# A change to a kernel

A Trainium2 kernel in raw Bass. Each change is traced through the code before it is run; then its result is given, and at the end why.

## The inputs

From the reference program:

~~~python
kernel_name = 'mk_flamingo_gated_d1_seqx_r4_b92c81'
~~~

The reference program's inputs, by name, type and shape:

~~~text
x: float32 [2, 1024, 256]
ctx_1024: float32 [2, 77, 256]
g_xattn: float32 [1]
g_ffn: float32 [1]
L0_xattn_ln_gamma: float32 [256]
L0_xattn_ln_beta: float32 [256]
L0_xattn_w_q: float32 [256, 1024]
L0_xattn_w_kv: float32 [256, 2048]
L0_xattn_w_out: float32 [1024, 256]
L0_xattn_b_out: float32 [256]
L0_xattn_gate: float32 [1]
L0_ffn_clip_x: float32 [1]
L0_ffn_clip_down: float32 [1]
L0_ffn_w_gate: float32 [704, 256]
L0_ffn_w_up: float32 [704, 256]
L0_ffn_w_down: float32 [256, 704]
~~~

## The kernel

This version passes the check below. Parts that the changes do not touch are left out, as marked.

~~~python
import concourse.bass as bass
from concourse import mybir
from contextlib import ExitStack
import numpy as np
def flamingo_gated_cross_attention_then_quantised_ffn(
    nc: bass.Bass,
    x_in: bass.AP,
    ctx_in: bass.AP,
    g_xattn: bass.AP,
    g_ffn: bass.AP,
    ln_gamma: bass.AP,
    ln_beta: bass.AP,
    w_q: bass.AP,
    w_kv: bass.AP,
    w_out: bass.AP,
    b_out: bass.AP,
    gate: bass.AP,
    clip_x: bass.AP,
    clip_down: bass.AP,
    w_gate: bass.AP,
    w_up: bass.AP,
    w_down: bass.AP,
    y_out: bass.AP,
):
    fp32, fp16, bf16 = mybir.dt.float32, mybir.dt.float16, mybir.dt.bfloat16
    ALU = mybir.AluOpType
    ACT = mybir.ActivationFunctionType
    AX = mybir.AxisListType
    P = 128
    B, S, D = x_in.shape
    KEYS = ctx_in.shape[1]
    INNER = w_q.shape[1]
    DH = 64
    H = INNER // DH
    PAIRS = H // 2
    SCALE = float(DH) ** -0.5
    FF = w_gate.shape[0]
    KD = D // P
    TILES = B * S // P
    BT = S // P
    HK = H * KEYS
    EPS = 1e-5
    QMAX = 127.0
    MAGIC = 1.5 * 2.0 ** 23
    HB = [6, 5, 5]
    H0 = [0, 6, 11]
    NB3 = 3
    JB = -(-HK // P)
    JLAST = HK - (JB - 1) * P + 1
    PTB = [4, 4, JB - 8]
    FB = FF // P
    FR = FF - FB * P
    assert FR * 2 == P and JLAST <= P
    ctx = ExitStack()
    with ctx:
        def sb(name, shape, dt):
            return ctx.enter_context(nc.sbuf_tensor(name, shape, dt))
        def sem(name):
            return ctx.enter_context(nc.semaphore(name))
        banks = [ctx.enter_context(nc.psum_tensor(f"bank{i}", [P, 512], fp32)) for i in range(8)]
# ... lines 61 to 66 left out
        M = M_room[:, :].rearrange("p (a i b h k) -> p a i b h k", a=2, i=KD, b=B, h=H)
        VW = sb("VW", [P, B, JB, 2, D], fp16)
        Ssb = sb("Ssb", [P, 2, JB * P], fp32)
        PT = sb("PT", [P, 2, 2, JB, P], fp16)
# ... lines 71 to 105 left out
        UNITS = 2 * (2 * FB + 1)
# ... lines 107 to 109 left out
        PREP = 3 * KD * INNER + 2 * PAIRS * D + 2 * PAIRS * B * KEYS + KD * B * KEYS + 4 * 512
        area = sb("area", [P, max(words + 2 * FB * 256 + 2 * 256, PREP)], fp32)
        at = [0]
        def carve(n):
            a = area[:, at[0]:at[0] + n]
            at[0] += n
            return a
# ... lines 117 to 125 left out
        VWT = area[:, 0:KD * B * (HK + 1)].rearrange("p (i b n) -> p i b n", i=KD, b=B)
# ... lines 127 to 177 left out
        s_exp = sem("exp_ready3")
        s_sum = sem("sum_ready")
        s_rsum = sem("rsum_ready")
        s_norm = sem("probs_ready3")
        s_pt = sem("probsT_ready3")
        s_hi = sem("probsT_hi3")
        s_lo = sem("probsT_lo3")
        s_pv = sem("attn_ready")
        s_x2 = sem("x2_ready")
        s_bn = sem("ln2_bn")
        s_mv = sem("ln2_mv")
        s_mvc = sem("ln2_mv_kept")
        s_xc = sem("xc_ready")
        s_am = sem("amax_ready")
        s_wr = sem("w_block_rounded")
        s_wi = sem("w_block_integers")
        s_wt = sem("w_block_transposed")
        s_we = sem("w_block_placed")
        s_wfix = sem("w_rest_placed")
        s_drow = sem("dscale_row_in_psum")
        s_drow_sb = sem("dscale_row_ready")
        s_ve2 = sem("ln2_var_eps")
        s_root2 = sem("ln2_root")
        s_rstd2 = sem("ln2_rstd")
        s_xm = sem("x_scale_step")
        s_colx = sem("xmax_column")
        s_rowx = sem("xmax_row_in_psum")
        s_onex = sem("xmax_one")
        s_allx = sem("xmax_all")
        s_xmul = sem("x_multipliers_ready")
        s_gus = sem("gate_up_scales_ready")
        s_xr = [sem(f"x_rounded{g}") for g in range(4)]
        s_xcl = sem("x_clipped")
        s_xq = sem("x_integers")
        s_xqp = sem("xqT_in_psum")
        s_xqT = sem("xqT_ready")
        s_g = sem("gate_in_psum")
        s_u = sem("up_in_psum")
        s_silu = sem("silu_ready")
        s_up = sem("up_copied")
        s_h = sem("h_by_dve")
        s_hp = sem("h_by_pool")
        s_hm = sem("h_max_ready")
        s_colh = sem("hmax_column")
        s_rowh = sem("hmax_row_in_psum")
        s_oneh = sem("hmax_one")
        s_allh = sem("hmax_all")
        s_hs = sem("h_scale_step")
        s_hinv = sem("h_scale_ready")
        s_orow = sem("out_row_ready")
        s_hr = sem("h_rounded")
        s_hc = sem("h_clipped")
        s_hq = sem("h_integers")
        s_dn = sem("down_ready")
        s_ot = sem("out_scaled")
        s_y = sem("y_ready")
        s_ylast = sem("y_last_ready")
        s_store = [sem(f"y_stored{a}") for a in range(4)]
        KJ = [(0, 3), (3, 6), (6, 8)]
        MJ = [slice(a + e, min(a + 6, H), 2) for a in range(0, H, 6) for e in range(2)]
        J_CTX = 0
        J_K = 1
        J_COL = J_K + len(KJ)
        J_WQ = J_COL + 1
        J_M = J_WQ + 4
        J_X0 = J_M + KD * len(MJ)
        J_V = J_X0 + KD
        J_X1 = J_V + len(KJ)
        J_X2 = J_X1 + KD
        J_VT = J_X2 + KD
        J_X3 = J_VT + KD * len(MJ)
        J_VW = J_X3 + KD
        JOBS = J_VW + B * JB // 2
        J_X = [J_X0, J_X1, J_X2, J_X3]
        bank_of = [n % 8 for n in range(J_X0)] + [3 + n % 5 for n in range(J_VW - J_X0)]\
            + [3 + (3 + n) % 5 for n in range(JOBS - J_VW)]
        def bank(n):
            return banks[bank_of[n]]
        def reads(n):
            return bank_of[:n + 1].count(bank_of[n])
        PER_HEAD = [(q + e, i) for q in range(0, len(MJ), 2) for i in range(KD) for e in range(2)]
        small_in = [g_xattn, gate, g_ffn, clip_x, clip_down]
        def permuted(n, hs):
            return bank(n)[:, 0:len(range(H)[hs]) * B * KEYS].rearrange("p (h b k) -> p b h k", b=B, k=KEYS)
        PIECES = [[(0, 1), (1, 3), (3, 5)], [(0, 3), (3, 5)], [(0, 3), (3, 5)], [(0, 3), (3, 5)]]
        def unit(n):
            half, q = divmod(n, 2 * FB + 1)
            return half, min(q // 2, FB), q % 2
        def h_dst(n):
            half, f, a = unit(n)
            if f == FB:
                return h_rest[:, 512 * half:512 * half + 512]
            return h_sb[:, f, 1024 * half + 512 * a:1024 * half + 512 * a + 512]
        def pieces():
            out = []
            for cnk in range(4):
                for a, z in PIECES[cnk]:
                    out.append((h_sb[:, a:z, 512 * cnk:512 * cnk + 512], hq[:, cnk % 2, a:z, :], 512 * (z - a)))
                if cnk % 2 == 0:
                    half = cnk // 2
                    out.append((h_rest[:, 512 * half:512 * half + 512], hq_rest[:, half, :], 512))
            return out
        PIECES_BY = [4, 6, 9, 11]
        SECOND = 6
        block = ctx.enter_context(nc.Block())
        @block.sync
        def _(sp):
            x_v = x_in.rearrange("b (t p) d -> p (b t) d", p=P)
            kv_v = w_kv.rearrange("(i p) n -> p i n", p=P)
            def load_x(g):
                sp.dma_start(x_sb[:, 4 * g:4 * g + 4, :], x_v[:, 4 * g:4 * g + 4, :]).then_inc(s_x[g], 16)
            sp.dma_start(ctx_sb, ctx_in.rearrange("b k d -> k b d")).then_inc(s_ctx, 16)
            for q, (a, z) in enumerate(((0, KJ[0][1]), (KJ[0][1], PAIRS))):
                sp.dma_start(wk_sb[:, :, P * a:P * z], kv_v[:, :, P * a:P * z]).then_inc(s_wk[q], 16)
            sp.dma_start(wq_sb, w_q.rearrange("(i p) n -> p i n", p=P)).then_inc(s_wq, 16)
            load_x(0)
            for n, a in enumerate((ln_gamma, ln_beta, b_out)):
                sp.dma_start(rows[KD * n:KD * n + KD, :], a.rearrange("(i p) -> i p", p=P)).then_inc(s_rows, 16)
            sp.dma_start(wv_sb, kv_v[:, :, INNER:2 * INNER]).then_inc(s_wv, 16)
            load_x(1)
            sp.dma_start(wo_sb, w_out.rearrange("(r p) n -> p r n", p=P)).then_inc(s_wo, 16)
            for n, a in enumerate(small_in):
                sp.dma_start(small[:, n:n + 1], a.rearrange("(a n) -> a n", a=1).to_broadcast([P, 1]))\
                    .then_inc(s_small, 16)
            load_x(2)
            load_x(3)
            for n, w in enumerate((w_gate, w_up)):
                sp.dma_start(wf[:, 0:FB, n, :], w[0:FB * P, :].rearrange("(f p) n -> p f n", p=P)).then_inc(s_wf, 16)
                for half in range(2):
                    sp.dma_start(wf[FR * half:FR * half + FR, FB, n, :], w[FB * P:FF, :]).then_inc(s_wf, 16)
            d_v = w_down.rearrange("(i p) n -> p i n", p=P)
            sp.dma_start(wdf[:, :, 0:FF], d_v).then_inc(s_wd, 16)
            sp.dma_start(wdf[:, :, FF:FF + FR], d_v[:, :, FB * P:FF]).then_inc(s_wd, 16)
            y_v = y_out.rearrange("b (t p) d -> p (b t) d", p=P)
            for g in range(3):
                sp.wait_ge(s_y, 2 * (g + 1))
                sp.dma_start(y_v[:, 4 * g:4 * g + 4, :], y_sb[:, g % 2, :, :]).then_inc(s_store[g], 16)
            for q, s in enumerate((s_y, s_ylast)):
                sp.wait_ge(s, 7 if q == 0 else 1)
                sp.dma_start(y_v[:, 12 + 2 * q:14 + 2 * q, :], y_sb[:, 1, 2 * q:2 * q + 2, :]).then_inc(s_store[3], 16)
            for g in range(4):
                sp.wait_ge(s_store[g], 32 if g == 3 else 16)
        @block.gpsimd
        def _(pool):
            pool.memset(ident[:, :], 0.0).then_inc(s_ident, 1)
            pool.wait_ge(s_ident, 1)
            pool.affine_select(out=ident[:, :], in_=ident[:, :], compare_op=ALU.not_equal, fill=1.0,
                               base=0, pattern=[[-1, P]], channel_multiplier=1).then_inc(s_ident, 1)
            pool.wait_ge(s_ident, 2)
            pool.tensor_copy(ident16[:, :], ident[:, :]).then_inc(s_ident, 1)
            pool.memset(ones_row[:, :], 1.0).then_inc(s_const, 1)
            pool.memset(negmagic[:, :], -MAGIC).then_inc(s_const, 1)
            pool.memset(magic[:, :], MAGIC).then_inc(s_const, 1)
            pool.memset(Ssb[:, :, HK:HK + 1], 1.0).then_inc(s_const, 1)
            pool.memset(Ssb[:, :, HK + 1:JB * P], 0.0).then_inc(s_const, 1)
            def low(g):
                for i in range(KD):
                    q = KD * g + i
                    dst = xnT[:, :, i, 512 * g:512 * g + 512]
                    pool.wait_ge(s_xhi, q + 1)
                    pool.tensor_tensor(dst[:, 1, :], xt[:, q % 4, :], dst[:, 0, :], ALU.subtract).then_inc(s_xlo, 1)
            def view(a, par, c):
                return a[:, par, H0[c] * KEYS:(H0[c] + HB[c]) * KEYS].rearrange("p (h k) -> p h k", k=KEYS)
            def wide(a, par, c):
                return a[:, par, H0[c]:H0[c] + HB[c]].unsqueeze(2).to_broadcast([P, HB[c], KEYS])
            def normalise(i, par, parts=range(NB3)):
                pool.wait_ge(s_rsum, i + 1)
                for c in parts:
                    v = view(Ssb, par, c)
                    pool.tensor_tensor(v, v, wide(rs, par, c), ALU.mult).then_inc(s_norm, 1)
            def shift(i, par):
                for c in range(NB3):
                    v = view(Ssb, par, c)
                    pool.wait_ge(s_max, 3 * i + c + 1)
                    pool.tensor_tensor(v, v, wide(mx, par, c), ALU.subtract).then_inc(s_sub, 1)
            low(0)
            shift(0, 0)
            low(1)
            normalise(0, 0)
            low(2)
            shift(1, 1)
            low(3)
            with pool.Fori(1, TILES // 2) as pair:
                i = pool.snap(pair * 2)
                for u in range(2):
                    normalise(i + (u - 1), 1 - u)
                    shift(i + u, u)
            normalise(TILES - 1, 1, range(NB3 - 1))
            pool.wait_ge(s_we, FB + 1)
            gu = wT[:, :, 0:2 * KD, :]
            pool.tensor_copy(gu[:, FB + 1, :, FR:P], gu[:, FB, :, FR:P]).then_inc(s_wfix, 1)
            pool.memset(gu[:, FB + 1, :, 0:FR], 0.0).then_inc(s_wfix, 1)
            pool.wait_ge(s_wfix, 1)
            pool.memset(gu[:, FB, :, FR:P], 0.0).then_inc(s_wfix, 1)
            pool.wait_ge(s_xmul, 1)
            for g in (2, 3):
                for t in range(4 * g, 4 * g + 4):
                    ins = pool.tensor_scalar(xc[:, t, :], xc[:, t, :], xmul[:, t:t + 1], MAGIC, ALU.mult, ALU.add)
                ins.then_inc(s_xr[g], 1)
            for n in range(1, UNITS, 2):
                pool.wait_ge(s_up, n // 2 + 1)
                pool.tensor_tensor(h_dst(n), silu[:, n % 3, :], up_sb[:, n // 2 % 2, :], ALU.mult).then_inc(s_hp, 1)
            for n in range(TILES // 2 - 1):
                pool.wait_ge(s_ot, n + 1)
                if n >= 4 and n % 2 == 0:
                    pool.wait_ge(s_store[n // 2 - 2], 16)
                pool.tensor_tensor(y_sb[:, (n // 2) % 2, 2 * (n % 2):2 * (n % 2) + 2, :], otmp[:, n % 2, :, :],
                                   x_sb[:, 2 * n:2 * n + 2, :], ALU.add).then_inc(s_y, 1)
        @block.scalar
        def _(act):
            act.preload_act_table(ACT.Sqrt)
            def read(n, out, in_, func=ACT.Copy, **kw):
                act.wait_ge(s_job, n + 1)
                return act.activation(out, in_, func, **kw)
            def done(n, ins):
                ins.then_inc(s_read[bank_of[n]], 1)
            def projected(j0, dst, scale, qs):
                for q in qs:
                    a, z = KJ[q]
                    n = j0 + q
                    done(n, read(n, dst[:, a:z, :].rearrange("p r n -> p (r n)"),
                                 bank(n)[:, 0:(z - a) * B * KEYS], scale=scale))
            def affine(g):
                for i in range(KD):
                    q = KD * g + i
                    if q >= 4:
                        act.wait_ge(s_xlo, q - 3)
                    n = J_X[g] + i
                    done(n, read(n, xt[:, q % 4, :], bank(n)[:, :], ACT.Identity, scale=cols[:, i:i + 1],
                                 bias=cols[:, KD + i:KD + i + 1]))
            def part(par, c):
                return Ssb[:, par, H0[c] * KEYS:(H0[c] + HB[c]) * KEYS]
            def hi(t, par, first=False):
                for c in range(NB3):
                    act.wait_ge(s_pt, 3 * t + c + 1)
                    if c == 0 and not first:
                        act.wait_ge(s_pv, t - 1)
                    act.activation(PT[:, par, 0, 4 * c:4 * c + PTB[c], :].rearrange("p j t -> p (j t)"),
                                   banks[3 + c][:, 0:PTB[c] * P], ACT.Copy).then_inc(s_hi, 1)
            def copies(i, par, first=False):
                for c in range(NB3):
                    act.wait_ge(s_scores, 3 * i + c + 1)
                    if c == 0 and not first:
                        act.wait_ge(s_pt, 3 * (i - 1))
                    act.activation(part(par, c), banks[c][:, 0:HB[c] * KEYS], ACT.Copy).then_inc(s_copied, 1)
            def exps(i, par, also=None):
                for c in range(NB3):
                    if also is not None and c == NB3 - 1:
                        act.wait_ge(s_wt, also + 1)
                    act.wait_ge(s_sub, 3 * i + c + 1)
                    act.activation(part(par, c), part(par, c), ACT.Exp).then_inc(s_exp, 1)
            def roots(g):
                act.wait_ge(s_ve1, g + 1)
                act.activation(root[:, 0, 4 * g:4 * g + 4], var_e[:, 0, 4 * g:4 * g + 4], ACT.Sqrt).then_inc(s_root1, 1)
            def folded(qs):
                for q in qs:
                    n = J_VW + q
                    b, j = divmod(2 * q, JB)
                    src = bank(n)[:, :].rearrange("p (j n) -> p j n", j=2)
                    if j + 2 < JB:
                        read(n, VW[:, b, j:j + 2, 0, :], src).then_inc(s_vwhi, 1)
                    else:
                        read(n, VW[:, b, j, 0, :], src[:, 0, :])
                        act.activation(VW[0:JLAST, b, j + 1, 0, :], src[0:JLAST, 1, :], ACT.Copy).then_inc(s_vwhi, 1)
            done(J_CTX, read(J_CTX, ctxT.rearrange("p i n -> p (i n)"), bank(J_CTX)[:, 0:KD * B * KEYS]))
            projected(J_K, kT, SCALE, range(3))
            for q in range(4):
                n = J_WQ + q
                if q == 0:
                    done(J_COL, read(J_COL, cols[:, :], bank(J_COL)[:, 0:3 * KD]))
                done(n, read(n, wqT[:, 2 * q:2 * q + 2, :].rearrange("p r n -> p (r n)"), bank(n)[:, :]))
            for k, (q, i) in enumerate(PER_HEAD):
                if k == 2:
                    roots(0)
                n = J_M + k
                read(n, M[:, 0, i, :, MJ[q], :], permuted(n, MJ[q])).then_inc(s_Mhi, 1)
            act.wait_ge(s_read[bank_of[J_COL]], reads(J_COL))
            affine(0)
            projected(J_V, vT, 1.0, range(2))
            roots(1)
            projected(J_V, vT, 1.0, [2])
            copies(0, 0, True)
            roots(2)
            roots(3)
            act.wait_ge(s_small, 16 * len(small_in))
            act.activation(sc[:, 0:3], small[:, 0:3], ACT.Tanh).then_inc(s_gate, 1)
            act.activation(sc[:, 3:5], small[:, 3:5], ACT.Exp, scale=-1.0).then_inc(s_gate, 1)
            affine(1)
            exps(0, 0)
            copies(1, 1, True)
            for b in range(B):
                act.activation(VWT[:, :, b, HK], cols[:, 2 * KD:3 * KD], ACT.Copy).then_inc(s_bcol, 1)
            affine(2)
            for k, (q, i) in enumerate(PER_HEAD):
                if k == 8:
                    exps(1, 1)
                n = J_VT + k
                dst = VWT[:, i, :, 0:HK].rearrange("p b (h k) -> p b h k", k=KEYS)[:, :, MJ[q], :]
                done(n, read(n, dst, permuted(n, MJ[q])))
            affine(3)
            hi(0, 0, True)
            copies(2, 0)
            folded(range(0, 5))
            exps(2, 0)
            folded(range(5, B * JB // 2))
            hi(1, 1, True)
            copies(3, 1)
            exps(3, 1)
            act.wait_ge(s_wready, 1)
            with act.Fori(2, TILES // 2) as pair:
                i = act.snap(pair * 2)
                f = act.snap(pair - 2)
                hi(i - 2, 0)
                copies(i, 0)
                exps(i, 0)
                for n in range(2):
                    src = wf[:, bass.ds(f, 1), n, :].rearrange("p f n -> p (f n)")
                    act.activation(w_round[:, KD * n:KD * n + KD, :].rearrange("p i n -> p (i n)"), src, ACT.Identity,
                                   scale=winv[:, bass.ds(f, 1), n], bias=magic[:, 0:1])
                for n in range(KD):
                    ins = act.activation(w_round[:, 2 * KD + n, :], wdf[:, n, bass.ds(f * P, P)], ACT.Identity,
                                         scale=dinv[:, n:n + 1], bias=magic[:, 0:1])
                ins.then_inc(s_wr, 1)
                hi(i - 1, 1)
                act.wait_ge(s_wr, f + 1)
                act.activation(w_int[:, :, :], w_round[:, :, :], ACT.Identity, bias=negmagic[:, 0:1]).then_inc(s_wi, 1)
                copies(i + 1, 1)
                exps(i + 1, 1, also=f)
                act.activation(wT[:, bass.ds(f, 1), :, :].rearrange("p f i n -> p (f i n)"),
                               banks[7][:, :].bitcast(bf16)[:, 0:3 * D], ACT.Copy).then_inc(s_we, 1)
            hi(TILES - 2, 0)
            act.preload_act_table(ACT.Sqrt)
            hi(TILES - 1, 1)
            act.wait_ge(s_drow, 1)
            act.activation(dscale_row[:, :], banks[7][:, 0:D], ACT.Copy).then_inc(s_drow_sb, 1)
            act.wait_ge(s_ve2, 1)
            act.activation(root[:, 1, :], var_e[:, 1, :], ACT.Sqrt).then_inc(s_root2, 1)
            act.preload_act_table(ACT.Silu)
            act.wait_ge(s_xmul, 1)
            for t in range(4, 8):
                ins = act.activation(xc[:, t, :], xc[:, t, :], ACT.Identity, scale=xmul[:, t:t + 1],
                                     bias=magic[:, 0:1])
            ins.then_inc(s_xr[1], 1)
            def spread(g):
                act.wait_ge(s_xqp, g + 1)
                act.activation(xqT[:, :, 512 * g:512 * g + 512],
                               banks[6 + g % 2][:, :].bitcast(bf16).rearrange("p (i t) -> p i t", i=KD),
                               ACT.Copy).then_inc(s_xqT, 1)
            spread(0)
            spread(1)
            act.wait_ge(s_gus, 1)
            for n in range(UNITS):
                if n == SECOND:
                    spread(2)
                    spread(3)
                _, f, _ = unit(n)
                act.wait_ge(s_g, n + 1)
                if n >= 3:
                    if n % 2:
                        act.wait_ge(s_h, (n - 3) // 2 + 1)
                    else:
                        act.wait_ge(s_hp, (n - 3) // 2 + 1)
                act.activation(silu[:, n % 3, :], banks[n % 3][:, :], ACT.Silu, scale=gus[:, f, 0:1])\
                    .then_inc(s_silu, 1)
                if n % 2:
                    act.wait_ge(s_u, n + 1)
                    if n >= 4:
                        act.wait_ge(s_hp, n // 2 - 1)
# ... lines 546 to 556 left out
        def _(dve):
            steps = {}
            def link(ins, s):
                steps[s.name] = steps.get(s.name, 0) + 1
                ins.then_inc(s, 1)
                dve.wait_ge(s, steps[s.name])
            def newton(n, a, z, done):
                r, w, v = rstd[:, n, a:z], nwt[:, n, a:z], var_e[:, n, a:z]
                link(dve.reciprocal(r, root[:, n, a:z]), s_newton)
                link(dve.tensor_tensor(w, r, r, ALU.mult), s_newton)
                link(dve.tensor_tensor(w, w, v, ALU.mult), s_newton)
                link(dve.tensor_scalar(w, w, -0.5, 1.5, ALU.mult, ALU.add), s_newton)
                dve.tensor_tensor(r, r, w, ALU.mult).then_inc(done, 1)
            def statistics(g):
                dve.wait_ge(s_x[g], 16)
                for t in range(4 * g, 4 * g + 4):
                    ins = dve.bn_stats(st1[:, t, :], x_sb[:, t, :])
                link(ins, s_st1)
                for t in range(4 * g, 4 * g + 4):
                    ins = dve.bn_aggr(mv1[:, t, :], st1[:, t, :])
                link(ins, s_mv1)
                dve.tensor_scalar(var_e[:, 0, 4 * g:4 * g + 4], mv1[:, 4 * g:4 * g + 4, 1], 1.0 + EPS, EPS * EPS,
                                  ALU.mult, ALU.add).then_inc(s_ve1, 1)
            def deviations(g):
                dve.wait_ge(s_root1, g + 1)
                newton(0, 4 * g, 4 * g + 4, s_rstd1)
            def normalised(g):
                dve.wait_ge(s_rstd1, g + 1)
                if g >= 2:
                    dve.wait_ge(s_job, J_X[g - 2] + KD)
                for q in range(4):
                    t = 4 * g + q
                    ins = dve.tensor_scalar(xn[:, g % 2, q, :], x_sb[:, t, :], mv1[:, t, 0:1], rstd[:, 0, t:t + 1],
                                            ALU.subtract, ALU.mult)
                ins.then_inc(s_xn[g], 1)
            def high(g):
                for i in range(KD):
                    q = KD * g + i
                    n = J_X[g] + i
                    dve.wait_ge(s_read[bank_of[n]], reads(n))
                    dve.tensor_copy(xnT[:, 0, i, 512 * g:512 * g + 512], xt[:, q % 4, :]).then_inc(s_xhi, 1)
            def lo(t, par, c):
                dve.wait_ge(s_hi, 3 * t + c + 1)
                flat = PT[:, par, :, 4 * c:4 * c + PTB[c], :].rearrange("p a j t -> p a (j t)")
                dve.tensor_tensor(flat[:, 1, :], banks[3 + c][:, 0:PTB[c] * P], flat[:, 0, :], ALU.subtract)\
                    .then_inc(s_lo, 1)
            def heads(par, c):
                return Ssb[:, par, H0[c] * KEYS:(H0[c] + HB[c]) * KEYS].rearrange("p (h k) -> p h k", k=KEYS)
            def maxima(i, par, c):
                dve.wait_ge(s_copied, 3 * i + c + 1)
                dve.tensor_reduce(mx[:, par, H0[c]:H0[c] + HB[c]], heads(par, c), AX.X, ALU.max).then_inc(s_max, 1)
            def sums(i, par):
                for c in range(NB3):
                    dve.wait_ge(s_exp, 3 * i + c + 1)
                    ins = dve.tensor_reduce(sm[:, par, H0[c]:H0[c] + HB[c]], heads(par, c), AX.X, ALU.add)
                ins.then_inc(s_sum, 1)
                dve.wait_ge(s_sum, i + 1)
                dve.reciprocal(rs[:, par, :], sm[:, par, :]).then_inc(s_rsum, 1)
            def largest(t):
                xcs = xc[:, bass.ds(t, 1), :].rearrange("p a n -> p (a n)")
                dve.tensor_reduce(amax[:, bass.ds(t, 1)], xcs, AX.X, ALU.max, apply_absolute_value=True)\
                    .then_inc(s_am, 1)
# ... lines 619 to 623 left out
                    for c in range(NB3):
                        lo(i - 2, par, c)
                if res:
                    xs = x_sb[:, bass.ds(t, 1), :].rearrange("p a n -> p (a n)")
                    xcs = xc[:, bass.ds(t, 1), :].rearrange("p a n -> p (a n)")
                    mvt = mv2[:, bass.ds(t, 1), :].rearrange("p a n -> p (a n)")
                    dve.wait_ge(s_pv, t + 1)
                    dve.scalar_tensor_tensor(out=xs, in0=banks[bk][:, 0:D], scalar=sc[:, 5:6], in1=xs,
                                             op0=ALU.mult, op1=ALU.add).then_inc(s_x2, 1)
                if soft:
                    maxima(i, par, 0)
                if res:
                    dve.wait_ge(s_x2, t + 1)
                if soft:
                    maxima(i, par, 1)
                if res:
                    dve.bn_stats(st2[:, tp, :], xs).then_inc(s_bn, 1)
                    dve.wait_ge(s_bn, t + 1)
                if soft:
                    maxima(i, par, 2)
                if res:
                    dve.bn_aggr(mvp[:, tp, :], st2[:, tp, :]).then_inc(s_mv, 1)
                if big:
                    largest(i - 4)
                if res:
                    dve.wait_ge(s_mv, t + 1)
                    dve.tensor_scalar(xcs, xs, mvp[:, tp, 0:1], None, ALU.subtract).then_inc(s_xc, 1)
                    dve.tensor_copy(mvt, mvp[:, tp, :]).then_inc(s_mvc, 1)
                if soft:
                    sums(i, par)
            def folded(qs):
                for q in qs:
                    n = J_VW + q
                    b, j = divmod(2 * q, JB)
                    src = bank(n)[:, :].rearrange("p (j n) -> p j n", j=2)
                    dve.wait_ge(s_vwhi, q + 1)
                    if j + 2 < JB:
                        ins = dve.tensor_tensor(VW[:, b, j:j + 2, 1, :], src, VW[:, b, j:j + 2, 0, :], ALU.subtract)
                    else:
                        dve.tensor_tensor(VW[:, b, j, 1, :], src[:, 0, :], VW[:, b, j, 0, :], ALU.subtract)
                        ins = dve.tensor_tensor(VW[0:JLAST, b, j + 1, 1, :], src[0:JLAST, 1, :],
                                                VW[0:JLAST, b, j + 1, 0, :], ALU.subtract)
                    ins.then_inc(s_read[bank_of[n]], 1)
            statistics(0)
            for k, (q, i) in enumerate(PER_HEAD):
                if k == 4:
                    deviations(0)
                    normalised(0)
                n, hs = J_M + k, MJ[q]
                dve.wait_ge(s_Mhi, k + 1)
                dve.tensor_tensor(M[:, 1, i, :, hs, :], permuted(n, hs), M[:, 0, i, :, hs, :], ALU.subtract)\
                    .then_inc(s_read[bank_of[n]], 1)
            high(0)
            statistics(1)
            deviations(1)
            normalised(1)
            statistics(2)
            statistics(3)
            for c in range(NB3):
                maxima(0, 0, c)
            deviations(2)
            normalised(2)
            high(1)
            sums(0, 0)
            deviations(3)
            normalised(3)
            for c in range(NB3):
                maxima(1, 1, c)
            high(2)
            dve.wait_ge(s_gate, 2)
            dve.tensor_tensor(sc[:, 5:6], sc[:, 0:1], sc[:, 1:2], ALU.mult).then_inc(s_tgate, 1)
            dve.tensor_scalar(sc[:, 6:8], sc[:, 3:5], 1.0, None, ALU.add).then_inc(s_tgate, 1)
            dve.wait_ge(s_tgate, 2)
            dve.reciprocal(sc[:, 8:10], sc[:, 6:8]).then_inc(s_tgate, 1)
            dve.wait_ge(s_wf, 16 * 6)
            link(dve.tensor_reduce(wmax[:, :, :], wf[:, :, :, :], AX.X, ALU.max, apply_absolute_value=True), s_wmax)
            link(dve.tensor_scalar(wscale[:, :, :], wmax[:, :, :], 1.0 / QMAX, None, ALU.mult), s_wmax)
            link(dve.reciprocal(winv[:, :, :], wscale[:, :, :]), s_wmax)
            sums(1, 1)
            for c in range(NB3):
                lo(0, 0, c)
            high(3)
            for c in range(NB3):
                maxima(2, 0, c)
            folded(range(0, 5))
            sums(2, 0)
            folded(range(5, B * JB // 2))
            dve.wait_ge(s_wd, 16 * 2)
            link(dve.tensor_reduce(dmax[:, :], wdf[:, :, :], AX.X, ALU.max, apply_absolute_value=True), s_wmax)
            link(dve.tensor_scalar(dscale[:, :], dmax[:, :], 1.0 / QMAX, None, ALU.mult), s_wmax)
            dve.reciprocal(dinv[:, :], dscale[:, :]).then_inc(s_wready, 1)
            dve.wait_ge(s_tgate, 3)
            step(3, 1, big=False)
            with dve.Fori(2, TILES // 2) as pair:
                i = dve.snap(pair * 2)
                for u in range(2):
                    step(i + u, u)
            dve.wait_ge(s_rsum, TILES)
            rs_last = rs[:, 1, H0[2]:H].unsqueeze(2).to_broadcast([P, HB[2], KEYS])
            dve.tensor_tensor(heads(1, 2), heads(1, 2), rs_last, ALU.mult).then_inc(s_norm, 1)
            step(TILES, 0, soft=False)
            step(TILES + 1, 1, soft=False)
            step(TILES + 2, 0, soft=False, low=False, bk=0)
            dve.wait_ge(s_mvc, TILES)
            dve.tensor_scalar(var_e[:, 1, :], mv2[:, :, 1], EPS, None, ALU.add).then_inc(s_ve2, 1)
            dve.wait_ge(s_xc, TILES)
            largest(TILES - 1)
            dve.wait_ge(s_root2, 1)
            newton(1, 0, TILES, s_rstd2)
            dve.wait_ge(s_rstd2, 1)
            dve.wait_ge(s_am, TILES)
            link(dve.tensor_tensor(xmul[:, :], amax[:, :], rstd[:, 1, :], ALU.mult), s_xm)
            dve.tensor_reduce(sc[:, 10:11], xmul[:, :], AX.X, ALU.max).then_inc(s_colx, 1)
            dve.wait_ge(s_rowx, 1)
            dve.tensor_reduce(row1[:, 0:1], banks[2][0:1, 0:P], AX.X, ALU.max).then_inc(s_onex, 1)
            dve.wait_ge(s_allx, 1)
            link(dve.tensor_scalar(sc[:, 11:12], banks[1][:, 0:1], sc[:, 8:9], 1.0 / QMAX, ALU.mult, ALU.mult), s_xm)
            link(dve.reciprocal(sc[:, 12:13], sc[:, 11:12]), s_xm)
            dve.tensor_scalar(xmul[:, :], rstd[:, 1, :], sc[:, 12:13], None, ALU.mult).then_inc(s_xmul, 1)
            dve.wait_ge(s_xmul, 1)
            for t in range(4):
                ins = dve.tensor_scalar(xc[:, t, :], xc[:, t, :], xmul[:, t:t + 1], MAGIC, ALU.mult, ALU.add)
            ins.then_inc(s_xr[0], 1)
            dve.tensor_scalar(gus[:, :, :], wscale[:, :, :], sc[:, 11:12], None, ALU.mult).then_inc(s_gus, 1)
            def integers(g):
                dve.wait_ge(s_xr[g], 1)
                if g >= 2:
                    dve.wait_ge(s_xqp, g - 1)
                dve.tensor_scalar(xq[:, g % 2, :, :], xc[:, 4 * g:4 * g + 4, :], MAGIC + QMAX, MAGIC, ALU.min,
                                  ALU.subtract).then_inc(s_xcl, 1)
                dve.wait_ge(s_xcl, g + 1)
                dve.tensor_scalar(xq[:, g % 2, :, :], xq[:, g % 2, :, :], -QMAX - 1.0, None, ALU.max).then_inc(s_xq, 1)
            integers(0)
            integers(1)
            dve.wait_ge(s_gus, 1)
            def h_max(n):
                if n % 2:
                    dve.wait_ge(s_hp, n // 2 + 1)
                else:
                    dve.wait_ge(s_h, n // 2 + 1)
                dve.tensor_reduce(hm[:, n:n + 1], h_dst(n), AX.X, ALU.max, apply_absolute_value=True).then_inc(s_hm, 1)
            for n in range(0, UNITS, 2):
                if n == 2:
                    integers(2)
                    integers(3)
                _, f, _ = unit(n)
                dve.wait_ge(s_silu, n + 1)
                dve.wait_ge(s_u, n + 1)
# ... lines 772 to 791 left out
            def scaled(n):
                dve.wait_ge(s_dn, n + 1)
                if n >= 2:
                    dve.wait_ge(s_y, n - 1)
                dve.tensor_tensor(otmp[:, n % 2, :, :],
                                  banks[n % 6][:, :].rearrange("p (t n) -> p t n", t=2),
                                  out_row[:, :].unsqueeze(1).to_broadcast([P, 2, D]), ALU.mult).then_inc(s_ot, 1)
# ... lines 799 to 821 left out
        def _(pe):
            def claim(n):
                if reads(n) > 1:
                    pe.wait_ge(s_read[bank_of[n]], reads(n) - 1)
            def was_read(n):
                pe.wait_ge(s_read[bank_of[n]], reads(n))
# ... lines 828 to 835 left out
            def project(j0, w):
                for q, (a, z) in enumerate(KJ):
                    n = j0 + q
                    if w is wk_sb and q < 2:
                        pe.wait_ge(s_wk[q], 16)
                    claim(n)
                    for r in range(a, z):
                        for i in range(KD):
                            ins = pe.matmul(bank(n)[:, (r - a) * B * KEYS:(r - a + 1) * B * KEYS],
                                            w[:, i, P * r:P * r + P], ctxT[:, i, :], start=i == 0, stop=i == KD - 1)
                    ins.then_inc(s_job, 1)
            def per_head(j0, left, right, made):
                for q in range(0, len(MJ), 2):
                    for n in made[q // 2]:
                        was_read(n)
                    for i in range(KD):
                        n = j0 + KD * q + 2 * i
                        claim(n)
                        claim(n + 1)
                        for k in range(len(range(H)[MJ[q]])):
                            for e in range(2):
                                h = range(H)[MJ[q + e]][k]
                                o = DH * e
                                ins = pe.matmul(bank(n + e)[:, k * B * KEYS:(k + 1) * B * KEYS],
                                                left[o:o + DH, h // 2, P * i:P * i + P], right[o:o + DH, h // 2, :],
                                                start=True, stop=True)
                        ins.then_inc(s_job, 2)
            def transposed_x(g):
                pe.wait_ge(s_xn[g], 1)
                for i in range(KD):
                    n = J_X[g] + i
                    if reads(n) > 1:
                        claim(n)
                    for q in range(4):
                        ins = pe.transpose(bank(n)[:, P * q:P * q + P], xn[:, g % 2, q, P * i:P * i + P], ident[:, :])
                    ins.then_inc(s_job, 1)
            def scores(i, bt, first=False):
                for c in range(NB3):
                    if not first:
                        pe.wait_ge(s_copied, 3 * (i - 1) + c + 1)
                    k = 0
                    for kd in range(KD):
                        for a, m in ((0, 0), (1, 0), (0, 1)):
                            rhs = M[:, m, kd, bass.ds(bt, 1), H0[c]:H0[c] + HB[c], :].rearrange("p b h k -> p (b h k)")
                            ins = pe.matmul(banks[c][:, 0:HB[c] * KEYS], xnT[:, a, kd, bass.ds(i * P, P)], rhs,
                                            start=k == 0, stop=k == 3 * KD - 1)
                            k += 1
                    ins.then_inc(s_scores, 1)
            def transposes(t, par, first=False):
                pe.wait_ge(s_norm, 3 * t + 3)
                for c in range(NB3):
                    if not first:
                        pe.wait_ge(s_lo, 3 * (t - 1) + c + 1)
                    for j in range(PTB[c]):
                        blk = 4 * c + j
                        ins = pe.transpose(banks[3 + c][:, P * j:P * j + P], Ssb[:, par, P * blk:P * blk + P],
                                           ident[:, :])
                    ins.then_inc(s_pt, 1)
            def attend(t, bt, par, first=False, bk=6):
                pe.wait_ge(s_lo, 3 * t + 3)
                if not first:
                    pe.wait_ge(s_x2, t)
                k = 0
                for j in range(JB):
                    n = P if j < JB - 1 else JLAST
                    for a, m in ((0, 0), (0, 1), (1, 0)):
                        rhs = VW[0:n, bass.ds(bt, 1), j, m, :].rearrange("p b n -> p (b n)")
                        ins = pe.matmul(banks[bk][:, 0:D], PT[0:n, par, a, j, :], rhs, start=k == 0,
                                        stop=k == 3 * JB - 1)
                        k += 1
                ins.then_inc(s_pv, 1)
            was_read(J_CTX)
            project(J_K, wk_sb)
            pe.wait_ge(s_rows, 16 * 3)
            pe.transpose(bank(J_COL)[:, 0:3 * KD], rows[:, :], ident[0:3 * KD, 0:3 * KD]).then_inc(s_job, 1)
            pe.wait_ge(s_wq, 16)
            for q in range(4):
                n = J_WQ + q
                claim(n)
                for r in range(2):
                    for i in range(KD):
                        ins = pe.transpose(bank(n)[:, D * r + P * i:D * r + P * i + P],
                                           wq_sb[:, i, P * (2 * q + r):P * (2 * q + r) + P], ident[:, :])
                ins.then_inc(s_job, 1)
            per_head(J_M, wqT, kT, [[J_K, J_WQ, J_WQ + 1], [J_K + 1, J_WQ + 2], [J_K + 2, J_WQ + 3]])
            transposed_x(0)
            pe.wait_ge(s_wv, 16)
            project(J_V, wv_sb)
            for n in range(J_M, J_X0):
                was_read(n)
            pe.wait_ge(s_xlo, KD)
            scores(0, 0, True)
            transposed_x(1)
            scores(1, 0)
            transposed_x(2)
            pe.wait_ge(s_wo, 16)
            per_head(J_VT, wo_sb, vT, [[J_V], [J_V + 1], [J_V + 2]])
            transposed_x(3)
            for c in range(NB3):
                was_read(max(n for n in range(J_VW) if bank_of[n] == 3 + c))
            pe.wait_ge(s_const, 5)
            transposes(0, 0, True)
            scores(2, 0)
            for n in range(J_VT, J_X3):
                was_read(n)
            pe.wait_ge(s_bcol, B)
            for q in range(B * JB // 2):
                if q == 5:
                    scores(3, 0)
                n = J_VW + q
                claim(n)
                if 2 <= q < 5:
                    pe.wait_ge(s_lo, q - 1)
                for k in range(2):
                    b, j = divmod(2 * q + k, JB)
                    w = P if j < JB - 1 else JLAST
                    for i in range(KD):
                        ins = pe.transpose(bank(n)[0:w, D * k + P * i:D * k + P * i + P],
                                           VWT[:, i, b, P * j:P * j + w], ident[:, :])
                ins.then_inc(s_job, 1)
            for n in range(JOBS - 5, JOBS):
                was_read(n)
            transposes(1, 1)
            attend(0, 0, 0, True)
            attend(1, 0, 1)
            pe.wait_ge(s_xlo, 4 * KD)
            with pe.Fori(2, TILES // 2) as pair:
                i = pe.snap(pair * 2)
                f = pe.snap(pair - 2)
                bs = pe.snap(pair // (BT // 2))
                ba = pe.snap((pair - 1) // (BT // 2))
                transposes(i - 2, 0)
                scores(i, bs)
                attend(i - 2, ba, 0)
                transposes(i - 1, 1)
                scores(i + 1, bs)
                pe.wait_ge(s_wi, f + 1)
                dst = banks[7][:, :].bitcast(bf16)
                for n in range(3 * KD):
                    ins = pe.transpose(dst[:, P * n:P * n + P], w_int[:, n, :], ident16[:, :])
                ins.then_inc(s_wt, 1)
                attend(i - 1, ba, 1)
            transposes(TILES - 2, 0)
            pe.wait_ge(s_we, FB + 1)
            for i in range(KD):
                ins = pe.matmul(banks[7][:, P * i:P * i + P], dscale[:, i:i + 1].to_broadcast([P, P]), ident[:, :],
                                start=True, stop=True)
            ins.then_inc(s_drow, 1)
            transposes(TILES - 1, 1)
            attend(TILES - 2, B - 1, 0)
            attend(TILES - 1, B - 1, 1, True, bk=0)
            pe.wait_ge(s_colx, 1)
            pe.transpose(banks[2][0:1, 0:P], sc[:, 10:11], ident[:, :]).then_inc(s_rowx, 1)
            pe.wait_ge(s_onex, 1)
            pe.matmul(banks[1][:, 0:1], ones_row[:, :], row1[:, 0:1], start=True, stop=True).then_inc(s_allx, 1)
            pe.wait_ge(s_drow_sb, 1)
            def transposed_integers(g):
                pe.wait_ge(s_xq, g + 1)
                if g >= 2:
                    pe.wait_ge(s_xqT, g - 1)
                dst = banks[6 + g % 2][:, :].bitcast(bf16).rearrange("p (i t) -> p i t", i=KD)
                for q in range(4):
                    for i in range(KD):
                        ins = pe.transpose(dst[:, i, P * q:P * q + P], xq[:, g % 2, q, P * i:P * i + P],
                                           ident16[:, :])
                ins.then_inc(s_xqp, 1)
            transposed_integers(0)
            transposed_integers(1)
            pe.wait_ge(s_wfix, 3)
            pe.wait_ge(s_gus, 1)
            for n in range(UNITS):
                if n == SECOND - 1:
# ... lines 1008 to 1012 left out
                for w, bk, s in ((0, n % 3, s_g), (KD, 3 + n % 3, s_u)):
# ... lines 1014 to 1021 left out
                    for blk, cnk in terms:
                        for i in range(KD):
                            ins = pe.matmul(banks[bk][:, :], wT[:, blk, w + i, :], xqT[:, i, 512 * cnk:512 * cnk + 512],
                                            start=k == 0, stop=k == KD * len(terms) - 1)
                            k += 1
                    ins.then_inc(s, 1)
# ... lines 1028 to 1049 left out
_INS = ['x', 'ctx_1024', 'g_xattn', 'g_ffn', 'L0_xattn_ln_gamma', 'L0_xattn_ln_beta', 'L0_xattn_w_q',
        'L0_xattn_w_kv', 'L0_xattn_w_out', 'L0_xattn_b_out', 'L0_xattn_gate', 'L0_ffn_clip_x',
        'L0_ffn_clip_down', 'L0_ffn_w_gate', 'L0_ffn_w_up', 'L0_ffn_w_down']
_OUTS = [((2, 1024, 256), 'float32')]
def kernel(**inputs):
# ... lines 1055 to 1060 left out
    for name in _INS:
        a = _np.ascontiguousarray(inputs[name])
        arrays[f"in_{name}_dram"] = a
        args.append(nc.dram_tensor(f"in_{name}_dram", a.shape, _mybir.dt.from_np(a.dtype), kind="ExternalInput").ap())
    for i, (shape, dtype) in enumerate(_OUTS):
        dt = _mybir.dt.from_np(_np.dtype(dtype))
        args.append(nc.dram_tensor(f"out_{i}_dram", shape, dt, kind="ExternalOutput").ap())
    flamingo_gated_cross_attention_then_quantised_ffn(nc, *args)
    r = _run(nc, [arrays], core_ids=[0])
    got = tuple(r.results[0][f"out_{i}_dram"] for i in range(len(_OUTS)))
    return got[0]
~~~

## The check

Each version is built for the chip and then run in the instruction-level simulator with its race detector on. The run must end, and the outputs must be finite and agree with the reference within bounds. A version can fail by a data race, a semaphore race, a deadlock, NaN or inf, wrong values, a read of memory that it has not written, or a refusal by the build. The simulator fills memory that was never written with NaN and refuses most reads of bytes that still belong to an earlier tile. The race detector takes semaphore waits and drains, with what follows from them, as order. Queue order serves between TensorE's matmuls and transposes, except in the row-tile case below; on another engine it does not order a compute instruction's write after an earlier compute instruction's read, whatever the distance. It also counts as data races, when nothing orders them, two engines on one PSUM bank and 32-partition quadrant, reads included; two matmuls from different row tiles of one tiling mode into one bank and quadrant; and two Pool instructions in which different Q7 cores both read or both write the same 16 partitions, the cores being counted from each operand's start partition. A wait on an engine's compute instruction covers its earlier compute instructions. Most reads of SBUF or PSUM bytes last written under another tensor's name are refused, padding included.

## Change 1, to the kernel above

~~~diff
--- before.py
+++ after.py
@@ -243,9 +243,9 @@
         J_X0 = J_M + KD * len(MJ)
         J_V = J_X0 + KD
         J_X1 = J_V + len(KJ)
-        J_X2 = J_X1 + KD
-        J_VT = J_X2 + KD
-        J_X3 = J_VT + KD * len(MJ)
+        J_VT = J_X1 + KD
+        J_X2 = J_VT + KD * len(MJ)
+        J_X3 = J_X2 + KD
         J_VW = J_X3 + KD
         JOBS = J_VW + B * JB // 2
         J_X = [J_X0, J_X1, J_X2, J_X3]
@@ -467,13 +467,13 @@
             copies(1, 1, True)
             for b in range(B):
                 act.activation(VWT[:, :, b, HK], cols[:, 2 * KD:3 * KD], ACT.Copy).then_inc(s_bcol, 1)
-            affine(2)
             for k, (q, i) in enumerate(PER_HEAD):
                 if k == 8:
                     exps(1, 1)
                 n = J_VT + k
                 dst = VWT[:, i, :, 0:HK].rearrange("p b (h k) -> p b h k", k=KEYS)[:, :, MJ[q], :]
                 done(n, read(n, dst, permuted(n, MJ[q])))
+            affine(2)
             affine(3)
             hi(0, 0, True)
             copies(2, 0)
@@ -689,7 +689,6 @@
             normalised(3)
             for c in range(NB3):
                 maxima(1, 1, c)
-            high(2)
             dve.wait_ge(s_gate, 2)
             dve.tensor_tensor(sc[:, 5:6], sc[:, 0:1], sc[:, 1:2], ALU.mult).then_inc(s_tgate, 1)
             dve.tensor_scalar(sc[:, 6:8], sc[:, 3:5], 1.0, None, ALU.add).then_inc(s_tgate, 1)
@@ -700,6 +699,7 @@
             link(dve.tensor_scalar(wscale[:, :, :], wmax[:, :, :], 1.0 / QMAX, None, ALU.mult), s_wmax)
             link(dve.reciprocal(winv[:, :, :], wscale[:, :, :]), s_wmax)
             sums(1, 1)
+            high(2)
             for c in range(NB3):
                 lo(0, 0, c)
             high(3)
@@ -927,16 +927,16 @@
             scores(0, 0, True)
             transposed_x(1)
             scores(1, 0)
-            transposed_x(2)
             pe.wait_ge(s_wo, 16)
             per_head(J_VT, wo_sb, vT, [[J_V], [J_V + 1], [J_V + 2]])
+            transposed_x(2)
             transposed_x(3)
             for c in range(NB3):
                 was_read(max(n for n in range(J_VW) if bank_of[n] == 3 + c))
             pe.wait_ge(s_const, 5)
             transposes(0, 0, True)
             scores(2, 0)
-            for n in range(J_VT, J_X3):
+            for n in range(J_VT, J_X2):
                 was_read(n)
             pe.wait_ge(s_bcol, B)
             for q in range(B * JB // 2):
~~~

### Trace

1. The diff, hunk by hunk.
 - Job constants: J_VT moves ahead of J_X2. This renumbers jobs, and through `bank_of` and `reads` their banks and s_read counts.
 - ACT: `affine(2)` moves behind the VT copies, which contain `exps(1, 1)`. It touches xt, VWT, s_read, s_job, s_exp.
 - DVE: `high(2)` leaves its place after `maxima(1, 1, c)`.
 - DVE: `high(2)` returns after `sums(1, 1)`. It touches xt, xnT, s_xhi.
 - PE: `transposed_x(2)` moves behind `per_head(J_VT, ...)`.
 - PE: the was_read range becomes J_VT to J_X2.

2. Numbers. KD = 2 (D = 256), `KJ` has 3 entries and `MJ` has 6 (a = 0, 6, 12 with two e each). So J_K = 1, J_COL = 4, J_WQ = 5, J_M = 9, J_X0 = 21, J_V = 23, J_X1 = 26. Before, J_X2 = 28, J_VT = 30, J_X3 = 42. After, J_VT = 28, J_X2 = 40, J_X3 = 42, J_VW = 44. `bank_of` depends only on n: from 21 on it is 3 + (n - 21) % 5. X2 now has jobs 40 and 41 on banks 7 and 3, X3 has 42 and 43 on banks 4 and 5, and VT runs from 28 (bank 5) to 39 (bank 6).

3. Does PE issue jobs in number order, as one s_job requires? New PE order: X1 (26, 27), `scores(1, 0)`, VT 28 to 39, X2 40 and 41, X3 42 and 43, then VW. The order is ascending. ACT consumes VT, then `affine(2)`, then `affine(3)`, which is also ascending, so s_read on each bank rises in job order. On bank 3 the last jobs before VW are 26, 31, 36, 41, all released by ACT. The changed range J_VT to J_X2 still covers exactly the twelve VT jobs. This closes.

4. Does `affine(2)` in its later place overwrite xt too soon? For g = 2, q = 4 and 5 use slots 0 and 1; `act.wait_ge(s_xlo, q - 3)` asks for 1 and 2, the subtractions of slots 0 and 1 by Pool, each of which waited for the DVE copy. For g = 3, q = 6 and 7 ask for 3 and 4. The waits travel with the function, so this closes.

5. Does `transposes(0, 0, True)` on PE find banks 3 to 5 free? The maximum n below J_VW per bank is 41, 42 and 43. Their s_read comes from `affine(2)` and `affine(3)` on ACT, ahead of `hi(0, 0, True)`. No wait of ACT on PE is turned around there.

6. The DVE move: who needs `high(2)`, and what does `sums(1, 1)` need? `high(2)` is the source of s_xhi counts 5 and 6; `high(0)` and `high(1)` give only 4. Its consumer is Pool's `low(2)`: for i = 0, q = 4, `pool.wait_ge(s_xhi, q + 1)` asks for 5.

7. Pool's order is untouched by the diff: `low(0)`, `shift(0, 0)`, `low(1)`, `normalise(0, 0)`, `low(2)`, `shift(1, 1)`, `low(3)`. So `shift(1, 1)`, which raises s_sub to 4, 5, 6, is queued behind the wait for s_xhi of 5. The Trainium skill gives GpSimd's queue as strict FIFO, so a blocked wait holds what follows it.

8. ACT's `exps(1, 1)`, at k == 8 in the VT loop, does `act.wait_ge(s_sub, 3 * i + c + 1)` with i = 1, c = 0: s_sub of 4. `shift(0, 0)` gave only 3. So ACT waits for `shift(1, 1)` before it raises s_exp from 3 to 4.

9. DVE's `sums(1, 1)` does `dve.wait_ge(s_exp, 3 * i + c + 1)`: 4 for c = 0. Now `high(2)` stands behind it. The cycle: DVE in `sums(1, 1)` needs s_exp 4 from ACT; ACT in `exps(1, 1)` needs s_sub 4 from Pool; Pool in `low(2)` needs s_xhi 5 from DVE's `high(2)`, behind `sums(1, 1)`. Can another increment break it? s_xhi is raised only in `high`, s_sub only in `shift`, s_exp only in `exps`; in printed code `high(3)` is later still. In the old order `high(2)` came before `sums(1, 1)`, with its source `affine(2)` before `exps(1, 1)`. The cycle holds on every schedule.

10. Remaining places: ACT's VWT bulk writes now come before `affine(2)`, but the bias column `act.activation(VWT[:, :, b, HK], ...)` already preceded it, and each VT read waits for s_job of its own later job. The left-out carving lines for area are not guessed at; nothing printed shows a new conflict before the stall.

11. Forecast: the renumbering, banks and xt slots are consistent, but moving `high(2)` behind `sums(1, 1)` without moving Pool's `low(2)` closes a three-engine wait cycle, certain on every schedule. The run should stop in a deadlock, with s_xhi at 4, s_sub at 3 and s_exp at 3.

Verdict before the run: it deadlocks (chance of passing: 2 in 100).

### Result

The version deadlocked.

~~~text
DeadlockException: Deadlock detected!
simulate(): machine quiescent with 39 timeline(s) still parked — deadlock:
  core 0 I-125: parked on SemWait { wait: SyncWait { sync_type: semaphore, id: 138, ant_name: Some("xnT_hi_ready"), wait_mode: sem_ge_imm, wait_value: Some(5), wait_reg: None }, receive_overhead_ns: 35 }
  core 0 I-1657: parked on SemWait { wait: SyncWait { sync_type: semaphore, id: 120, ant_name: Some("bank_read3"), wait_mode: sem_ge_imm, wait_value: Some(7), wait_reg: None }, receive_overhead_ns: 29 }
[cut]
~~~

## Why change 1 failed

Another version passed the same check. Against the failing version:

~~~diff
--- before.py
+++ after.py
@@ -354,8 +354,8 @@
             shift(0, 0)
             low(1)
             normalise(0, 0)
+            shift(1, 1)
             low(2)
-            shift(1, 1)
             low(3)
             with pool.Fori(1, TILES // 2) as pair:
                 i = pool.snap(pair * 2)
~~~

The printed message shows a wait for `xnT_hi_ready` to reach 5. That is `pool.wait_ge(s_xhi, q + 1)` with q = 4, in `low(2)`. Only `high(2)` raises the count past 4, and it needs the two xt tiles of `affine(2)`.

The change puts `affine(2)` behind `exps(1, 1)` on ACT. `exps(1, 1)` needs s_sub at 4, but `shift(1, 1)` is queued behind `low(2)` on Pool. So Pool waits on DVE, DVE on ACT, and ACT on Pool. A second cycle runs through `sums(1, 1)`, which needs s_exp at 4 and now stands before `high(2)`.

The other printed wait, `bank_read3` at 7, is most likely PE's `claim(41)`. Its seventh read is VT job 36 (k = 8), which ACT reaches only after `exps(1, 1)`. The lines for ACT and DVE are cut.

In the first kernel `affine(2)` came before `exps(1, 1)` and `high(2)` before `sums(1, 1)`. Issuing `shift(1, 1)` before `low(2)` cures it: `shift(1, 1)` needs only `maxima(1, 1, c)`.

The rule comes from the code's waits plus a Trainium skill page: GpSimd, ScalarE and VectorE queues are strict FIFO. A chip would hang too (not run).

The trace in hindsight. The forecast was right. Steps 6 to 9 decided it: s_xhi 5, s_sub 4 and s_exp 4 form the ring, and the printed wait for 5 is its Pool member. Step 9 is incomplete rather than wrong: it blames `high(2)` behind `sums(1, 1)`, yet moving `affine(2)` behind `exps(1, 1)` suffices alone, because `high(2)` waits for s_read of jobs 40 and 41 wherever it stands. The renumbering in steps 2 and 3 recounts correctly, and bank 3's wait for 7 fits it: jobs 3, 11, 19, 21, 26, 31, 36 come before 41. Step 10 left the carving of `area` open; the deadlock does not settle it, though the repaired version passed the check with it unchanged.

To carry over. When a stage such as `affine(2)` is moved past another wait on one engine, follow its consumers onto every other in-order queue, and check that none of them stands ahead of the work that the new predecessor waits for.
